# A change to a kernel

A Trainium2 kernel in raw Bass. Each change is traced through the code before it is run; then its result is given, and at the end why.

## The inputs

From the reference program:

~~~python
kernel_name = 'mk_decoder_postln_d1_seqx_r8_88abc5'
~~~

The reference program's inputs, by name, type and shape:

~~~text
x: float32 [4, 256, 256]
ctx_2048: float32 [4, 256, 256]
L0_attn_w_qkv: float32 [768, 256]
L0_attn_w_o: float32 [256, 256]
L0_xattn_Wh: float32 [2, 128, 128]
L0_xattn_wg_w: float32 [256, 256]
L0_xattn_wo_w: float32 [256, 256]
L0_xattn_gn_gamma: float32 [256]
L0_xattn_gn_beta: float32 [256]
L0_ffn_A: float32 [64, 16, 256]
L0_ffn_B: float32 [64, 256, 16]
L0_ffn_W: float32 [256, 256]
L0_ffn_bias: float32 [256]
~~~

## The kernel

This version passes the check below. Parts that the changes do not touch are left out, as marked.

~~~python
from contextlib import ExitStack
import concourse.bass as bass
from concourse import mybir
F32 = mybir.dt.float32
F32R = mybir.dt.float32r
BF16 = mybir.dt.bfloat16
U32 = mybir.dt.uint32
ALU = mybir.AluOpType
ACT = mybir.ActivationFunctionType
AX = mybir.AxisListType
P = 128
B, S, D = 4, 256, 256
KD = D // P
QT = S // P
NH, HD = 16, 16
XH = 2
EXP, RANK, TOPK = 64, 16, 4
ER = EXP * RANK
NEG = -3.0e38
HI = 3 * HD
HM = HI + 2
HB = 8
SG = 6
W_QK, W_V, W_O, W_H, W_G, W_O2, W_F = 0, 1024, 1536, 2048, 2304, 2816, 3328
W_N = 3840
W_CHUNKS = ((W_QK, W_V), (W_V, W_O), (W_O, W_N))
VW = 32
FFN_TILES = B * QT
def ffn_tile(u):
    q = u // 2
    return 2 * (q % 2) + u % 2, q // 2
def schedule():
    def norm(kind, n):
        return [(kind, n), ("pow", kind, n), ("norm", kind, n)]
    steps = [("xs", 0), ("qk", 0), ("xs", 1), ("v", 0), ("wr",), ("qk", 1), ("v", 1)]
    for g in range(SG):
        steps.append(("s", 0, g))
        if g == 2:
            steps.append(("xs", 2))
    steps += [("nm", 0), ("mt", 0)]
    for i in range(B):
        if i + 2 < B:
            steps.append(("qk", i + 2))
        if i >= 1:
            steps.append(("o", i - 1))
        for g in range(SG):
            if i + 1 < B:
                steps.append(("s", i + 1, g))
            steps.append(("t", i, g))
            if i >= 1 and g == 1:
                steps.append(("at", i - 1))
            if i >= 1 and g == 2:
                steps += [("wo", i - 1)] + norm("n1", i - 1)
            if g == 3 and i + 3 < B:
                steps.append(("xs", i + 3))
            if i >= 1 and g == 4:
                steps.append(("xt", i - 1))
        if i + 1 < B:
            steps.append(("nm", i + 1))
        if i >= 1:
            steps += [("gate", i - 1), ("xq", i - 1)]
        if i + 2 < B:
            steps.append(("v", i + 2))
        steps.append(("ot", i))
        if i + 1 < B:
            steps.append(("mt", i + 1))
    L = B - 1
    steps += [("o", L), ("cs", 0), ("cs", 1), ("at", L), ("xk", 0), ("wo", L)] + norm("n1", L)
    steps += [("xk", 1), ("xv", 0), ("xv", 1), ("xt", L), ("gate", L), ("xq", L), ("ab", 0), ("ab", 1), ("sx", 0),
              ("sx", 1), ("ra", 0), ("ra", 1), ("ab", 2), ("ab", 3),
              ("ox", 0), ("gs", 0), ("pow", "gs", 0), ("ox", 1), ("gs", 1), ("pow", "gs", 1), ("ga", 0, 0), ("ga", 0, 1),
              ("yt", 0), ("ga", 0, 2), ("ga", 0, 3), ("w2", 0), ("yt", 1)] + norm("n2", 0)
    steps += [("ga", 1, 0), ("ga", 1, 1), ("w2", 1), ("x2t", 0)] + norm("n2", 1)
    steps += [("yt", 2), ("ga", 1, 2), ("ga", 1, 3), ("ve", 0), ("w2", 2), ("x2t", 1), ("route", 0)] + norm("n2", 2)
    steps += [("pick", 0), ("yt", 3), ("ve", 1), ("sum", 0), ("spread", 0), ("w2", 3), ("x2t", 2), ("route", 1)]
    steps += norm("n2", 3) + [("pick", 1)]
    for u in range(2, FFN_TILES + 2):
        steps.append(("zt", u - 2))
        if u >= 3:
            steps.append(("norm", "n3", u - 3))
        if u < FFN_TILES:
            steps.append(("ve", u))
        if u == 2:
            steps.append(("x2t", 3))
        if u - 1 < FFN_TILES:
            steps += [("sum", u - 1), ("spread", u - 1)]
        if u < FFN_TILES:
            steps += [("route", u), ("pick", u)]
        steps += [("d", u - 2), ("n3", u - 2), ("pow", "n3", u - 2)]
    steps.append(("norm", "n3", FFN_TILES - 1))
    return steps
STEPS = schedule()
WIDE_SLOTS, NARROW_SLOTS = 3, 2
WIDE = [k for k in STEPS if k[0] in ("qk", "s", "t", "ot", "xk", "xv", "ox", "ve", "zt")]
NARROW = [k for step in STEPS for k in ([("o", step[1], t) for t in range(QT)] if step[0] == "o" else [step])
          if k[0] in ("v", "mt", "o", "at", "wo", "xt", "gate", "xq", "sx", "yt", "w2", "x2t", "d")]
SLOT = {k: n % WIDE_SLOTS for n, k in enumerate(WIDE)}
SLOT.update({k: n % NARROW_SLOTS for n, k in enumerate(NARROW)})
BEFORE = {k: WIDE[n - WIDE_SLOTS] for n, k in enumerate(WIDE) if n >= WIDE_SLOTS}
BEFORE.update({k: NARROW[n - NARROW_SLOTS] for n, k in enumerate(NARROW) if n >= NARROW_SLOTS})
NORMS = [k for k in STEPS if k[0] in ("n1", "gs", "n2", "n3")]
NORM_NO = {k: n for n, k in enumerate(NORMS)}
SETS = 3
SUMS = [k for k in NORMS if k[0] != "gs"]
SUM_NO = {k: n for n, k in enumerate(SUMS)}
def decoder_layer(nc, x, xT, cT, w, aT, bT, gam, bet, bias, decay, out):
    with ExitStack() as ctx:
        def sb(name, shape, dt=F32, stack=ctx):
            return stack.enter_context(nc.sbuf_tensor(name, shape, dt))
        def sem(name):
            return ctx.enter_context(nc.semaphore(name))
# ... lines 112 to 116 left out
        w_raw = sb("w_raw", [P, 4096])
        w_h = sb("w_h", [P, W_N], F32R)
        w_l = sb("w_l", [P, W_N], F32R)
        resid = sb("resid", [P, B, QT, D])
        act_raw = sb("act_raw", [P, KD, B * S])
        x1T_h = sb("x1T_h", [P, KD, S], F32R)
        x1T_l = sb("x1T_l", [P, KD, S], F32R)
        xq_h = sb("xq_h", [P, XH, B, S], F32R)
        xq_l = sb("xq_l", [P, XH, B, S], F32R)
        gb = sb("gb", [P, B, QT, D])
        gg = sb("gg", [P, B, QT, D])
# ... lines 128 to 139 left out
        aT_h = sb("aT_h", [P, KD, S], F32R)
        aT_l = sb("aT_l", [P, KD, S], F32R)
# ... lines 142 to 144 left out
        qk_h = sb("qk_h", [P, 4, S], F32R, att)
        qk_l = sb("qk_l", [P, 4, S], F32R, att)
        q_st = sb("q_st", [P, NH, S], F32R, att)
        k_st = sb("k_st", [P, NH, S], F32R, att)
        vs = [sb(f"vs{i}", [P, QT, NH, VW], F32, att) for i in range(2)]
        probs = sb("probs", [P, SG, 1024], F32, att)
        nm = sb("nm", [P, QT, NH], F32, att)
# ... lines 152 to 156 left out
        ea_l = sb("ea_l", [P, KD, ER], F32R)
        eb_h = sb("eb_h", [P, ER // P, D], F32R)
        eb_l = sb("eb_l", [P, ER // P, D], F32R)
        yT_h, yT_l = aT_h, aT_l
        ret = ExitStack()
        cT_h = sb("cT_h", [P, KD, B * S], F32R, ret)
        cT_l = sb("cT_l", [P, KD, B * S], F32R, ret)
# ... lines 164 to 177 left out
        n2 = sb("n2", [P, EXP])
# ... lines 179 to 181 left out
        route = [sb(f"route{i}", [P, EXP]) for i in range(2)]
# ... lines 183 to 187 left out
        wide_ps = [ctx.enter_context(nc.psum_tensor(f"wide{i}", [P, 1024], F32)) for i in range(WIDE_SLOTS)]
        narrow_ps = [ctx.enter_context(nc.psum_tensor(f"narrow{i}", [P, 512], F32)) for i in range(NARROW_SLOTS)]
        def wide(*key):
            return wide_ps[SLOT[key]]
        def narrow(*key):
            return narrow_ps[SLOT[key]]
        def flat(v):
            return v.rearrange("p k s -> p (k s)")
# ... lines 196 to 199 left out
        stacked = [sem(f"stacked{i}") for i in range(2)]
# ... lines 201 to 204 left out
        w_hi = [sem(f"w_hi{n}") for n in range(3)]
        w_lo = [sem(f"w_lo{n}") for n in range(3)]
        xT_hi, xT_lo, cT_hi, cT_lo, ab_hi, ab_lo = (sem(n) for n in ("xT_hi", "xT_lo", "cT_hi", "cT_lo", "ab_hi", "ab_lo"))
        full = {k: sem("pe_" + k) for k in ("qk", "v", "s", "mt", "t", "ot", "o", "at", "wo", "xt", "gate", "xq", "xk",
                                            "xv", "sx", "ox", "yt", "w2", "x2t", "ve", "zt", "d")}
        hi = {k: sem(k + "_hi") for k in ("qk", "at", "xt", "xq", "xk", "xv", "yt", "x2t", "zt")}
        lo = {k: sem(k + "_lo") for k in ("qk", "at", "xt", "xq", "xk", "xv", "yt", "x2t", "zt")}
        v_copied, maxed, nm_hi, nm_lo, nmT_copied, exped, cut_done, oT_copied, rden_done, attn_done = (
            sem(n) for n in ("v_copied", "maxed", "nm_hi", "nm_lo", "nmT_copied", "exped", "cut_done", "oT_copied",
                             "rden_done", "attn_done"))
# ... lines 215 to 218 left out
        abs_done, decayed, rA_hi, rA_lo, y_mul, y_done = (sem(n) for n in (
            "abs_done", "decayed", "rA_hi", "rA_lo", "y_mul", "y_done"))
# ... lines 221 to 242 left out
        def norm_tiles(key):
            return {"n1": 2, "gs": 4, "n2": 2, "n3": 1}[key[0]]
        def over(old):
            return normed[old[0]], norm_tiles(old) * (old[1] + 1)
        block = ctx.enter_context(nc.Block())
        @block.sync
        def _(sp):
            sp.dma_start(act_raw[:, :, 0:S], xT[:, :, 0:S]).then_inc(ld_x[0], 16)
            for b in range(1, B):
                sp.dma_start(act_raw[:, :, b * S:(b + 1) * S], xT[:, :, b * S:(b + 1) * S]).then_inc(ld_x[b], 16)
            for n, (dst, src) in enumerate(((gam_b, gam), (bet_b, bet), (bias_b, bias))):
                sp.dma_start(dst[:], src).then_inc(ld_vec[n], 16)
            sp.dma_start(resid[:], x).then_inc(ld_res, 16)
            def stack_scores(b):
                sp.wait_ge(hi["qk"], b + 1)
                sp.wait_ge(lo["qk"], b + 1)
                if b < 2:
                    sp.wait_ge(ones_ready, 2)
                else:
                    sp.wait_ge(full["t"], SG * (b - 1))
                for n, (q, k) in enumerate(((qk_h, qk_h), (qk_h, qk_l), (qk_l, qk_h))):
                    rows = slice(64 * (b % 2) + HD * n, 64 * (b % 2) + HD * (n + 1))
                    sp.dma_start(q_st[rows].bitcast(F32), q[:, 0:2, :].bitcast(F32)).then_inc(stacked[b % 2], 16)
                    sp.dma_start(k_st[rows].bitcast(F32), k[:, 2:4, :].bitcast(F32)).then_inc(stacked[b % 2], 16)
            def stack_max(b):
                sp.wait_ge(nmT_copied, b + 1)
                if b >= 2:
                    sp.wait_ge(full["t"], SG * (b - 1))
                row = 64 * (b % 2) + HI
                sp.dma_start(q_st[row:row + 2].bitcast(F32), nmT[:].bitcast(F32)).then_inc(nm_stacked[b % 2], 16)
            def after_wr():
                sp.wait_ge(w_lo[2], 1)
                sp.wait_ge(w_lo[1], 1)
                sp.wait_ge(w_lo[0], 1)
                sp.dma_start(w_raw[:, 0:2048], aT).then_inc(ld_a, 16)
                sp.dma_start(w_raw[:, 2048:4096], bT).then_inc(ld_b, 16)
            def after_split_x():
                sp.wait_ge(xT_lo, B)
                sp.dma_start(act_raw[:], cT).then_inc(ld_c, 16)
            def load_decay():
                sp.wait_ge(full["o"], 2 * B)
                sp.dma_start(dec[:], decay).then_inc(ld_dec, 16)
            def store(u):
                b, t = ffn_tile(u)
                sp.wait_ge(normed["n3"], u + 1)
                sp.dma_start(out[:, b, t, :], res[u % 2][:]).then_inc(stored[u % 2], 16)
            for step in STEPS:
                k, n = step[0], step[1:]
                if k == "qk":
                    stack_scores(*n)
                    if n[0] == 1:
                        after_wr()
                    if n[0] == B - 1:
                        after_split_x()
                elif k == "mt":
                    stack_max(*n)
                elif step == ("cs", 0):
# ... lines 300 to 302 left out
            for i in range(2):
                sp.wait_ge(stored[i], 16 * (FFN_TILES // 2))
        @block.scalar
        def _(act):
            for n, (a, b) in enumerate(W_CHUNKS):
                act.dma_start(w_raw[:, a:b], w[:, a:b]).then_inc(ld_w[n], 16)
            def w_split(n):
                a, b = W_CHUNKS[n]
                act.wait_ge(ld_w[n], 16)
                act.activation(w_h[:, a:b], w_raw[:, a:b], ACT.Copy).then_inc(w_hi[n], 1)
            def split_x(b):
                act.wait_ge(ld_x[b], 16)
                if b >= 2:
                    act.wait_ge(full["qk"], b - 1)
                    act.wait_ge(full["v"], b - 1)
                act.activation(xT_h[b % 2][:], act_raw[:, :, b * S:(b + 1) * S], ACT.Copy).then_inc(xT_hi, 1)
                if b < 2:
                    w_split(b)
            def split_hi(kind, n, dst, src):
                act.wait_ge(full[kind], n + 1)
                act.activation(dst, src, ACT.Copy).then_inc(hi[kind], 1)
            def qk(b):
                if b >= 1:
                    act.wait_ge(stacked[(b - 1) % 2], 96 * ((b - 1) // 2 + 1))
                split_hi("qk", b, qk_h[:], wide("qk", b)[:].rearrange("p (m s) -> p m s", m=4))
            def v(b):
                act.wait_ge(full["v"], b + 1)
                if b < 2:
                    act.wait_ge(v_ones, b + 1)
                else:
                    act.wait_ge(full["ot"], b - 1)
                act.activation(vs[b % 2][:].rearrange("p t h e -> p (t h) e")[:, :, 0:HD],
                               narrow("v", b)[:].rearrange("p (n d) -> p n d", d=HD), ACT.Copy)\
                   .then_inc(v_copied, 1)
            def mt(b):
                act.wait_ge(full["mt"], b + 1)
                if b >= 1:
                    act.wait_ge(nm_stacked[(b - 1) % 2], 16 * ((b - 1) // 2 + 1))
                act.activation(nmT[:], narrow("mt", b)[0:2 * NH, 0:S], ACT.Copy).then_inc(nmT_copied, 1)
            def t(b, g):
                act.wait_ge(full["t"], SG * b + g + 1)
                if b >= 1:
                    act.wait_ge(full["ot"], b)
                act.activation(probs[:, g, :], wide("t", b, g)[:], ACT.Exp, scale=HD ** -0.5).then_inc(exped, 1)
            def ot(b):
                act.wait_ge(full["ot"], b + 1)
                if b >= 1:
                    act.wait_ge(full["o"], 2 * b)
                act.activation(flat(oT[:]), wide("ot", b)[:], ACT.Copy).then_inc(oT_copied, 1)
            def at(b):
                if b >= 1:
                    act.wait_ge(full["wo"], b)
                split_hi("at", b, flat(aT_h[:]), narrow("at", b)[:])
            def xt(b):
                if b >= 1:
                    act.wait_ge(full["xq"], b)
                split_hi("xt", b, flat(x1T_h[:]), narrow("xt", b)[:])
            def gate(b):
                act.wait_ge(full["gate"], b + 1)
                act.activation(flat(gb[:, b]), narrow("gate", b)[:], ACT.Relu).then_inc(gated, 1)
            def xq(b):
                split_hi("xq", b, xq_h[:, :, b, :], narrow("xq", b)[:].rearrange("p (h s) -> p h s", h=XH))
            def split_context(c):
                if c == 0:
                    act.wait_ge(ld_c, 16)
                    act.wait_ge(full["o"], 2 * B)
                    act.activation(ones_r[:], ident[:], ACT.Copy, scale=0.0, bias=1.0).then_inc(ones_r_ready, 1)
                v_ = slice(c * 512, c * 512 + 512)
                act.activation(cT_h[:, :, v_], act_raw[:, :, v_], ACT.Copy).then_inc(cT_hi, 1)
            def xk(c):
                split_hi("xk", c, xk_h[:, :, c * 512:c * 512 + 512], wide("xk", c)[:].rearrange("p (h s) -> p h s", h=XH))
            def xv(c):
                act.wait_ge(full["xv"], c + 1)
                for n in range(2):
                    act.activation(xv_h[:, :, :, 2 * c + n, :],
                                   wide("xv", c)[:, n * 512:n * 512 + 512].rearrange("p (t h e) -> p t h e", t=QT, h=XH),
                                   ACT.Copy).then_inc(hi["xv"], 1)
            def experts_hi(n):
                act.wait_ge((ld_a, ld_b)[n // 2], 16)
                dst = ea_h[:, n] if n < 2 else flat(eb_h[:, 4 * n - 8:4 * n - 4])
                act.activation(dst, w_raw[:, n * 1024:(n + 1) * 1024], ACT.Copy).then_inc(ab_hi, 1)
            def sx(h):
                act.wait_ge(full["sx"], h + 1)
                act.activation(mag[:, h], narrow("sx", h)[:, 0:384], ACT.Abs).then_inc(abs_done, 1)
            def normalise(key, j, dst, src):
                i = NORM_NO[key] % SETS
                act.wait_ge(shift_done, NORM_NO[key] + 1)
                act.activation(dst, src, ACT.Identity, bias=shift[i][:, j:j + 1], scale=rstd[i][:, j:j + 1])\
                   .then_inc(normed[key[0]], 1)
            def norm(kind, n):
                for j in range(norm_tiles((kind, n))):
                    src = pre[SUM_NO[kind, n] % 2][:, j]
                    if kind == "n1":
                        dst = resid[:, n, j]
                    elif kind == "n2":
                        b, tt = ffn_tile(2 * n + j)
                        dst = resid[:, b, tt]
                    else:
                        if n >= 2:
                            act.wait_ge(stored[n % 2], 16 * (n // 2))
                        dst = res[n % 2][:]
                    normalise((kind, n), j, dst, src)
            def ga(tt, b):
                if B * tt + b >= 2:
                    act.wait_ge(y_mul, B * tt + b - 1)
                o = wide("ox", tt)[:].rearrange("p (h b e) -> p b h e", h=XH, b=B)[:, b]
                normalise(("gs", tt), b, attn[:, b % 2].rearrange("p (h e) -> p h e", h=XH), o)
            def yt(q):
                if q >= 1:
                    act.wait_ge(full["w2"], q)
                split_hi("yt", q, flat(yT_h[:]), narrow("yt", q)[:])
            def x2t(q):
                act.wait_ge(full["ox"], 2)
                split_hi("x2t", q, flat(x2T_h[:, q]), narrow("x2t", q)[:])
            def ve(u):
                act.wait_ge(full["ve"], u + 1)
                act.wait_ge(y_done, 2 * B)
                if u >= 1:
                    act.wait_ge(n2_done, u)
                act.activation(sq[:], wide("ve", u)[:], ACT.Square).then_inc(squared, 1)
                if u >= 2:
                    act.wait_ge(v_done, u - 1)
                act.activation(vc[u % 2][:], wide("ve", u)[:], ACT.Copy, scale=1.0 / TOPK ** 2).then_inc(vc_done, 1)
            def zt(u):
                if u >= 1:
                    act.wait_ge(full["d"], u)
                split_hi("zt", u, flat(zT_h[:]), wide("zt", u)[:])
            parts = {"xs": split_x, "wr": lambda: w_split(2), "qk": qk, "v": v, "mt": mt, "t": t, "ot": ot, "at": at,
                     "norm": norm, "xt": xt, "gate": gate, "xq": xq, "cs": split_context, "xk": xk, "xv": xv,
                     "ab": experts_hi, "sx": sx, "ga": ga, "yt": yt, "x2t": x2t, "ve": ve, "zt": zt}
            for step in STEPS:
# ... lines 434 to 436 left out
        def _(pool):
# ... lines 438 to 454 left out
            for i in range(2):
                pool.memset(k_st[64 * i + 32:64 * i + 64].bitcast(F32), 1.0).then_inc(ones_ready, 1)
                pool.wait_ge(ones_ready, i + 1)
            def low(dst, src, high, s):
                pool.tensor_tensor(dst, src, high.bitcast(F32), ALU.subtract).then_inc(s, 1)
            def wr():
                a, b = W_CHUNKS[2]
                pool.wait_ge(w_hi[2], 1)
                low(w_l[:, a:b], w_raw[:, a:b], w_h[:, a:b], w_lo[2])
            def cut(b, g):
                pool.wait_ge(exped, SG * b + g + 1)
                v = probs[:, g, :].rearrange("p (h q) -> p h q", q=S if g < 4 else P)[:, :, 0:P]
                pool.affine_select(out=v, in_=v, pattern=[[0, 4 if g < 4 else 8], [1, P]], compare_op=ALU.is_ge,
                                   fill=0.0, base=0, channel_multiplier=-1).then_inc(cut_done, 1)
            def power(key):
                no, n = NORM_NO[key], norm_tiles(key)
                i = no % SETS
                pool.wait_ge(var_done, no + 1)
                pool.tensor_tensor(rstd[i][:, 0:n], var_eps[i][:, 0:n], neg_half[:, 0:n], ALU.pow).then_inc(rstd_done, 1)
                pool.wait_ge(neg_done, no + 1)
                pool.wait_ge(rstd_done, no + 1)
                pool.tensor_tensor(shift[i][:, 0:n], neg_mean[i][:, 0:n], rstd[i][:, 0:n], ALU.mult)\
                    .then_inc(shift_done, 1)
            def gate(b):
                pool.wait_ge(gated, b + 1)
                if b == 0:
                    pool.wait_ge(ld_vec[0], 16)
                    pool.wait_ge(ld_vec[1], 16)
                pool.tensor_tensor(gg[:, b], gb[:, b], gam_b[:].unsqueeze(1).broadcast_to([P, QT, D]), ALU.mult)\
                    .then_inc(gg_done, 1)
                pool.wait_ge(gg_done, b + 1)
                pool.tensor_tensor(gb[:, b], gb[:, b], bet_b[:].unsqueeze(1).broadcast_to([P, QT, D]), ALU.mult)\
                    .then_inc(gb_done, 1)
            def experts_lo(n):
                pool.wait_ge(ab_hi, n + 1)
                dst, high = (ea_l[:, n], ea_h[:, n]) if n < 2 else (
                    flat(v_[:, 4 * n - 8:4 * n - 4]) for v_ in (eb_l, eb_h))
                low(dst, w_raw[:, n * 1024:(n + 1) * 1024], high, ab_lo)
            def ga(tt, b):
                pool.wait_ge(y_mul, B * tt + b + 1)
                pool.tensor_tensor(gg[:, b, tt], gg[:, b, tt], gb[:, b, tt], ALU.add).then_inc(y_done, 1)
            def add_bias(q):
                pool.wait_ge(full["x2t"], q + 1)
                if q == 0:
                    pool.wait_ge(ld_vec[2], 16)
                for j in range(2):
                    b, tt = ffn_tile(2 * q + j)
                    pool.tensor_tensor(resid[:, b, tt], resid[:, b, tt], bias_b[:], ALU.add).then_inc(biased, 1)
            def pick(u):
                pool.wait_ge(routed, u + 1)
                pool.wait_ge(vc_done, u + 1)
                v = vc[u % 2][:].rearrange("p (a r) -> p a r", r=RANK)
                pool.tensor_tensor(v, v, route[u % 2][:].unsqueeze(2).broadcast_to([P, EXP, RANK]), ALU.mult)\
                    .then_inc(picked, 1)
            def spread(u):
                pool.wait_ge(v_done, u + 1)
                if u >= 2:
                    pool.wait_ge(full["zt"], u - 1)
                pool.tensor_tensor(z[u % 2][:].rearrange("p (a r) -> p a r", r=RANK),
                                   route[u % 2][:].unsqueeze(2).broadcast_to([P, EXP, RANK]),
                                   vr[u % 2][:].unsqueeze(1).broadcast_to([P, EXP, RANK]), ALU.mult).then_inc(z_done, 1)
            parts = {"wr": wr, "t": cut, "pow": lambda *key: power(key), "gate": gate, "ab": experts_lo, "ga": ga, "x2t": add_bias, "pick": pick,
                     "spread": spread}
            for step in STEPS:
                if step[0] in parts:
                    parts[step[0]](*step[1:])
        @block.vector
        def _(dve):
            count = {"added": 0, "stat": 0, "mv": 0}
            def low(dst, src, high, s):
                dve.tensor_tensor(dst, src, high.bitcast(F32), ALU.subtract).then_inc(s, 1)
            def split_lo(kind, n, dst, src, high):
                dve.wait_ge(hi[kind], n + 1)
                low(dst, src, high, lo[kind])
            def w_low(n):
                a, b = W_CHUNKS[n]
                dve.wait_ge(w_hi[n], 1)
                low(w_l[:, a:b], w_raw[:, a:b], w_h[:, a:b], w_lo[n])
            def split_x(b):
                dve.wait_ge(xT_hi, b + 1)
                low(xT_l[b % 2][:], act_raw[:, :, b * S:(b + 1) * S], xT_h[b % 2][:], xT_lo)
                if b < 2:
                    w_low(b)
            def qk(b):
                split_lo("qk", b, qk_l[:], wide("qk", b)[:].rearrange("p (m s) -> p m s", m=4), qk_h[:])
            def row_max(b, g):
                dve.wait_ge(full["s"], SG * b + g + 1)
                if g < 2:
                    dst, keys = nm[:, 0, 8 * g:8 * g + 8], P
                else:
                    dst, keys = nm[:, 1, 4 * (g - 2):4 * (g - 2) + 4], S
                if b >= 1 and g == 0:
                    dve.wait_ge(nm_lo, b)
                dve.tensor_reduce(dst, wide("s", b, g)[:].rearrange("p (h k) -> p h k", k=keys), AX.X, ALU.max,
                                  negate=True).then_inc(maxed, 1)
            def split_max(b):
                dve.wait_ge(maxed, SG * (b + 1))
                if b >= 1:
                    dve.wait_ge(full["mt"], b)
                dve.tensor_copy(nm_hl[:, :, 0, :], nm[:]).then_inc(nm_hi, 1)
                dve.wait_ge(nm_hi, b + 1)
                low(nm_hl[:, :, 1, :], nm[:], nm_hl[:, :, 0, :], nm_lo)
# ... lines 557 to 581 left out
            def add_stats(key, psum, old):
                i, n = SUM_NO[key] % 2, norm_tiles(key)
                if SUM_NO[key] >= 2:
                    dve.wait_ge(*over(SUMS[SUM_NO[key] - 2]))
                dve.tensor_tensor(pre[i][:, 0:n], psum, old, ALU.add).then_inc(added, 1)
                count["added"] += 1
                dve.wait_ge(added, count["added"])
                statistics(key, [pre[i][:, j] for j in range(n)], 1e-5)
            def at(b):
                split_lo("at", b, flat(aT_l[:]), narrow("at", b)[:], flat(aT_h[:]))
            def n1(b):
                dve.wait_ge(full["wo"], b + 1)
                if b == 0:
                    dve.wait_ge(ld_res, 16)
                add_stats(("n1", b), narrow("wo", b)[:].rearrange("p (t d) -> p t d", t=QT), resid[:, b])
            def xt(b):
                split_lo("xt", b, flat(x1T_l[:]), narrow("xt", b)[:], flat(x1T_h[:]))
            def xq(b):
                split_lo("xq", b, xq_l[:, :, b, :], narrow("xq", b)[:].rearrange("p (h s) -> p h s", h=XH),
                         xq_h[:, :, b, :])
            def split_context(c):
                v = slice(c * 512, c * 512 + 512)
                dve.wait_ge(cT_hi, c + 1)
                low(cT_l[:, :, v], act_raw[:, :, v], cT_h[:, :, v], cT_lo)
            def xk(c):
                v = slice(c * 512, c * 512 + 512)
                split_lo("xk", c, xk_l[:, :, v], wide("xk", c)[:].rearrange("p (h s) -> p h s", h=XH), xk_h[:, :, v])
            def xv(c):
                for n in range(2):
                    b = 2 * c + n
                    split_lo("xv", b, xv_l[:, :, :, b, :],
                             wide("xv", c)[:, n * 512:n * 512 + 512].rearrange("p (t h e) -> p t h e", t=QT, h=XH),
                             xv_h[:, :, :, b, :])
            def retention_weights(h):
                if h == 0:
                    dve.wait_ge(ld_dec, 16)
                dve.wait_ge(abs_done, h + 1)
                dve.tensor_tensor(mag[:, h], mag[:, h], dec[:, h], ALU.mult).then_inc(decayed, 1)
                dve.wait_ge(decayed, h + 1)
                dve.tensor_scalar(rA_h[:, h], mag[:, h], 1.0, None, ALU.max).then_inc(rA_hi, 1)
                dve.wait_ge(rA_hi, h + 1)
                dve.scalar_tensor_tensor(out=rA_l[:, h], in0=mag[:, h], scalar=1.0, in1=rA_h[:, h].bitcast(F32),
                                         op0=ALU.max, op1=ALU.subtract).then_inc(rA_lo, 1)
            def gs(t):
                dve.wait_ge(full["ox"], t + 1)
                v = wide("ox", t)[:].rearrange("p (h b e) -> p b h e", h=XH, b=B)
                statistics(("gs", t), [v[:, b] for b in range(B)], 1e-3)
            def ga(t, b):
                dve.wait_ge(normed["gs"], B * t + b + 1)
                dve.wait_ge(gb_done, b + 1)
                dve.tensor_tensor(gg[:, b, t], gg[:, b, t], attn[:, b % 2], ALU.mult).then_inc(y_mul, 1)
            def yt(q):
                split_lo("yt", q, flat(yT_l[:]), narrow("yt", q)[:], flat(yT_h[:]))
            def n2_(q):
                t, b0 = q // 2, 2 * (q % 2)
                dve.wait_ge(full["w2"], q + 1)
                add_stats(("n2", q), narrow("w2", q)[:].rearrange("p (t d) -> p t d", t=2), resid[:, b0:b0 + 2, t])
            def x2t(q):
                split_lo("x2t", q, flat(x2T_l[:, q]), narrow("x2t", q)[:], flat(x2T_h[:, q]))
            def route_tile(u):
# ... lines 642 to 657 left out
            def sum_picked(u):
                dve.wait_ge(picked, u + 1)
                if u >= 2:
                    dve.wait_ge(z_done, u - 1)
                dve.tensor_reduce(vr[u % 2][:], vc[u % 2][:].rearrange("p (a r) -> p r a", r=RANK), AX.X, ALU.add)\
                   .then_inc(v_done, 1)
            def zt(u):
                split_lo("zt", u, flat(zT_l[:]), wide("zt", u)[:], flat(zT_h[:]))
            def n3(u):
                b, t = ffn_tile(u)
                dve.wait_ge(full["d"], u + 1)
                dve.wait_ge(biased, u + 1)
                add_stats(("n3", u), narrow("d", u)[:, 0:D].unsqueeze(1), resid[:, b, t:t + 1])
            parts = {"xs": split_x, "qk": qk, "s": row_max, "nm": split_max, "o": o, "at": at, "n1": n1, "xt": xt,
                     "xq": xq, "cs": split_context, "xk": xk, "xv": xv, "ra": retention_weights, "gs": gs, "ga": ga,
                     "yt": yt, "n2": n2_, "x2t": x2t, "route": route_tile, "sum": sum_picked, "zt": zt, "n3": n3}
            for step in STEPS:
# ... lines 675 to 677 left out
        def _(pe):
            def take(*key):
                if key in BEFORE:
                    pe.wait_ge(*released(BEFORE[key]))
            def three(dst, wh, wl, xh, xl, start, stop):
                pe.matmul(dst, wh, xh, start=start, stop=False)
                pe.matmul(dst, wh, xl, start=False, stop=False)
                return pe.matmul(dst, wl, xh, start=False, stop=stop)
            def qk(b):
                take("qk", b)
                pe.wait_ge(xT_lo, b + 1)
                if b == 0:
                    pe.wait_ge(w_lo[0], 1)
                for m in range(4):
                    for k in range(KD):
                        c = W_QK + k * 512 + m * P
                        mm = three(wide("qk", b)[:, m * S:(m + 1) * S], w_h[:, c:c + P], w_l[:, c:c + P],
                                   xT_h[b % 2][:, k], xT_l[b % 2][:, k], k == 0, k == KD - 1)
                mm.then_inc(full["qk"], 1)
            def by_weights(kind, n, xh, xl, col):
                take(kind, n)
                for t in range(2):
                    for k in range(KD):
                        c = col + k * D
                        mm = three(narrow(kind, n)[:, t * D:(t + 1) * D], xh[:, k, t * P:(t + 1) * P],
                                   xl[:, k, t * P:(t + 1) * P], w_h[:, c:c + D], w_l[:, c:c + D], k == 0, k == KD - 1)
                mm.then_inc(full[kind], 1)
            def v(b):
                if b == 0:
                    pe.wait_ge(w_lo[1], 1)
                by_weights("v", b, xT_h[b % 2], xT_l[b % 2], W_V)
# ... lines 709 to 725 left out
            def mt(b):
                take("mt", b)
                pe.wait_ge(nm_lo, b + 1)
                for t in range(QT):
                    mm = pe.transpose(narrow("mt", b)[0:2 * NH, t * P:(t + 1) * P],
                                      nm_hl[:, t].rearrange("p a h -> p (a h)").bitcast(F32), ident[:])
                mm.then_inc(full["mt"], 1)
            def t(b, g):
                take("t", b, g)
                if g == 0:
                    pe.wait_ge(nm_stacked[b % 2], 16 * (b // 2 + 1))
                rows = slice(64 * (b % 2), 64 * (b % 2) + HM)
                kt, heads, q0 = (0, range(4 * g, 4 * g + 4), 0) if g < 4 else (1, range(8 * g - 32, 8 * g - 24), P)
                for n, h in enumerate(heads):
                    mm = pe.matmul(wide("t", b, g)[:, n * (S - q0):(n + 1) * (S - q0)], k_st[rows, h, kt * P:(kt + 1) * P],
                                   q_st[rows, h, q0:S], start=True, stop=True)
                mm.then_inc(full["t"], 1)
# ... lines 743 to 758 left out
            def o(b):
                pe.wait_ge(oT_copied, b + 1)
                for t in range(QT):
                    take("o", b, t)
                    for g in range(4):
                        mm = pe.transpose(narrow("o", b, t)[:, g * P:(g + 1) * P], oT[:, g, t * P:(t + 1) * P], ident[:])
                    mm.then_inc(full["o"], 1)
            def turn(kind, n, tiles):
                take(kind, n)
                for k in range(KD):
                    for t in range(2):
                        mm = pe.transpose(narrow(kind, n)[:, k * S + t * P:k * S + (t + 1) * P],
                                          tiles[t][:, k * P:(k + 1) * P], ident[:])
                mm.then_inc(full[kind], 1)
            def at(b):
                pe.wait_ge(attn_done, 2 * b + 2)
                turn("at", b, [attn[:, t] for t in range(QT)])
            def wo(b):
                pe.wait_ge(lo["at"], b + 1)
                if b == 0:
                    pe.wait_ge(w_lo[2], 1)
                by_weights("wo", b, aT_h, aT_l, W_O)
            def xt(b):
                pe.wait_ge(normed["n1"], 2 * b + 2)
                turn("xt", b, [resid[:, b, t] for t in range(QT)])
            def gate(b):
                pe.wait_ge(lo["xt"], b + 1)
                by_weights("gate", b, x1T_h, x1T_l, W_G)
            def xq(b):
                take("xq", b)
                for h in range(XH):
                    c = W_H + h * P
                    mm = three(narrow("xq", b)[:, h * S:(h + 1) * S], w_h[:, c:c + P], w_l[:, c:c + P],
                               x1T_h[:, h], x1T_l[:, h], True, True)
                mm.then_inc(full["xq"], 1)
            def xk(c):
                take("xk", c)
                pe.wait_ge(cT_lo, c + 1)
                for h in range(XH):
                    w0 = W_H + h * P
                    mm = three(wide("xk", c)[:, h * 512:(h + 1) * 512], w_h[:, w0:w0 + P], w_l[:, w0:w0 + P],
                               cT_h[:, h, c * 512:(c + 1) * 512], cT_l[:, h, c * 512:(c + 1) * 512], True, True)
                mm.then_inc(full["xk"], 1)
            def xv(c):
                take("xv", c)
                for n in range(4):
                    s0 = c * 512 + n * P
                    for h in range(XH):
                        w0 = W_H + h * P
                        mm = three(wide("xv", c)[:, n * 256 + h * P:n * 256 + (h + 1) * P], cT_h[:, h, s0:s0 + P],
                                   cT_l[:, h, s0:s0 + P], w_h[:, w0:w0 + P], w_l[:, w0:w0 + P], True, True)
                mm.then_inc(full["xv"], 1)
# ... lines 811 to 822 left out
            def ox(t):
# ... lines 824 to 826 left out
                for h in range(XH):
# ... lines 828 to 834 left out
                    else:
                        mm = three(dst, rA_h[:, h, 256:384], rA_l[:, h, 256:384], v1h, v1l, False, True)
                mm.then_inc(full["ox"], 1)
            def yt(q):
                t_, b0 = q // 2, 2 * (q % 2)
                pe.wait_ge(y_done, B * t_ + b0 + 2)
                turn("yt", q, [gg[:, b0 + j, t_] for j in range(2)])
            def w2(q):
                pe.wait_ge(lo["yt"], q + 1)
                by_weights("w2", q, yT_h, yT_l, W_O2)
            def x2t(q):
                t_, b0 = q // 2, 2 * (q % 2)
                pe.wait_ge(normed["n2"], 2 * q + 2)
                turn("x2t", q, [resid[:, b0 + j, t_] for j in range(2)])
            def ve(u):
                q, j = u // 2, u % 2
                take("ve", u)
                pe.wait_ge(lo["x2t"], q + 1)
                if u == 0:
                    pe.wait_ge(ab_lo, 2)
                for c in range(2):
                    for k in range(KD):
                        mm = three(wide("ve", u)[:, c * 512:(c + 1) * 512], x2T_h[:, q, k, j * P:(j + 1) * P],
                                   x2T_l[:, q, k, j * P:(j + 1) * P], ea_h[:, k, c * 512:(c + 1) * 512],
                                   ea_l[:, k, c * 512:(c + 1) * 512], k == 0, k == KD - 1)
                mm.then_inc(full["ve"], 1)
            def zt(u):
                take("zt", u)
                pe.wait_ge(z_done, u + 1)
                for k in range(ER // P):
                    mm = pe.transpose(wide("zt", u)[:, k * P:(k + 1) * P], z[u % 2][:, k * P:(k + 1) * P], ident[:])
                mm.then_inc(full["zt"], 1)
# ... lines 867 to 898 left out
def kernel(x, ctx_2048, L0_attn_w_qkv, L0_attn_w_o, L0_xattn_Wh, L0_xattn_wg_w, L0_xattn_wo_w, L0_xattn_gn_gamma,
# ... lines 900 to 903 left out
    def rows(a):
        a = np.asarray(a)
        return a.reshape(a.shape[0] // P, P, a.shape[1]).transpose(1, 0, 2)
    def flat(a):
        return a.reshape(P, -1)
    def heads(a):
        return np.asarray(a).reshape(HB, 2, HD, D).transpose(1, 2, 0, 3).reshape(D, D)
# ... lines 911 to 928 left out
    args = [nc.dram_tensor(k, v.shape, mybir.dt.from_np(v.dtype), kind="ExternalInput").ap() for k, v in arrays.items()]
    args.append(nc.dram_tensor("out_dram", (P, B, QT, D), F32, kind="ExternalOutput").ap())
# ... lines 931 to 935 left out
~~~

## The check

Each version is built for the chip and then run in the instruction-level simulator with its race detector on. The run must end, and the outputs must be finite and agree with the reference within bounds. A version can fail by a data race, a semaphore race, a deadlock, NaN or inf, wrong values, a read of memory that it has not written, or a refusal by the build. The simulator fills memory that was never written with NaN and refuses most reads of bytes that still belong to an earlier tile. The race detector takes semaphore waits and drains, with what follows from them, as order. Queue order serves between TensorE's matmuls and transposes, except in the row-tile case below; on another engine it does not order a compute instruction's write after an earlier compute instruction's read, whatever the distance. It also counts as data races, when nothing orders them, two engines on one PSUM bank and 32-partition quadrant, reads included; two matmuls from different row tiles of one tiling mode into one bank and quadrant; and two Pool instructions in which different Q7 cores both read or both write the same 16 partitions, the cores being counted from each operand's start partition. A wait on an engine's compute instruction covers its earlier compute instructions. Most reads of SBUF or PSUM bytes last written under another tensor's name are refused, padding included.

## Change 1, to the kernel above

~~~diff
--- before.py
+++ after.py
@@ -30,58 +30,55 @@
     q = u // 2
     return 2 * (q % 2) + u % 2, q // 2
 def schedule():
-    def norm(kind, n):
-        return [(kind, n), ("pow", kind, n), ("norm", kind, n)]
-    steps = [("xs", 0), ("qk", 0), ("xs", 1), ("v", 0), ("wr",), ("qk", 1), ("v", 1)]
-    for g in range(SG):
-        steps.append(("s", 0, g))
-        if g == 2:
-            steps.append(("xs", 2))
-    steps += [("nm", 0), ("mt", 0)]
+    steps = [("xs", 0), ("ws", 0), ("ws", 1), ("qk", 0), ("stack", 0), ("xs", 1), ("v", 0), ("qk", 1), ("stack", 1),
+             ("v", 1), ("xs", 2)]
+    steps += [("s", 0, g) for g in range(SG)] + [("nm", 0), ("s", 1, 0), ("s", 1, 1), ("mt", 0), ("ws", 2)]
     for i in range(B):
+        for g in range(SG):
+            if g == 0 and i + 2 < B:
+                steps.append(("qk", i + 2))
+            steps.append(("t", i, g))
+            if i + 1 < B and g + 2 < SG:
+                steps.append(("s", i + 1, g + 2))
+            if i + 1 < B and g == 3:
+                steps.append(("nm", i + 1))
+            if i >= 1:
+                steps += {0: [("o", i - 1)], 1: [("at", i - 1)], 2: [("wo", i - 1), ("n1", i - 1), ("pow", "n1", i - 1)],
+                          4: [("norm", "n1", i - 1)]}.get(g, [])
+            if g == 2 and i + 3 < B:
+                steps.append(("xs", i + 3))
+        if i + 1 < B:
+            steps.append(("mt", i + 1))
         if i + 2 < B:
-            steps.append(("qk", i + 2))
+            steps.append(("stack", i + 2))
+        if i == 0:
+            steps += [("le",), ("lc",)]
         if i >= 1:
-            steps.append(("o", i - 1))
-        for g in range(SG):
-            if i + 1 < B:
-                steps.append(("s", i + 1, g))
-            steps.append(("t", i, g))
-            if i >= 1 and g == 1:
-                steps.append(("at", i - 1))
-            if i >= 1 and g == 2:
-                steps += [("wo", i - 1)] + norm("n1", i - 1)
-            if g == 3 and i + 3 < B:
-                steps.append(("xs", i + 3))
-            if i >= 1 and g == 4:
-                steps.append(("xt", i - 1))
-        if i + 1 < B:
-            steps.append(("nm", i + 1))
-        if i >= 1:
-            steps += [("gate", i - 1), ("xq", i - 1)]
+            steps.append(("xt", i - 1))
         if i + 2 < B:
             steps.append(("v", i + 2))
         steps.append(("ot", i))
-        if i + 1 < B:
-            steps.append(("mt", i + 1))
+        if i >= 1:
+            steps += [("xq", i - 1), ("gate", i - 1)]
+        if i + 2 < B:
+            steps += [("s", i + 2, 0), ("s", i + 2, 1)]
     L = B - 1
-    steps += [("o", L), ("cs", 0), ("cs", 1), ("at", L), ("xk", 0), ("wo", L)] + norm("n1", L)
-    steps += [("xk", 1), ("xv", 0), ("xv", 1), ("xt", L), ("gate", L), ("xq", L), ("ab", 0), ("ab", 1), ("sx", 0),
-              ("sx", 1), ("ra", 0), ("ra", 1), ("ab", 2), ("ab", 3),
-              ("ox", 0), ("gs", 0), ("pow", "gs", 0), ("ox", 1), ("gs", 1), ("pow", "gs", 1), ("ga", 0, 0), ("ga", 0, 1),
-              ("yt", 0), ("ga", 0, 2), ("ga", 0, 3), ("w2", 0), ("yt", 1)] + norm("n2", 0)
-    steps += [("ga", 1, 0), ("ga", 1, 1), ("w2", 1), ("x2t", 0)] + norm("n2", 1)
-    steps += [("yt", 2), ("ga", 1, 2), ("ga", 1, 3), ("ve", 0), ("w2", 2), ("x2t", 1), ("route", 0)] + norm("n2", 2)
-    steps += [("pick", 0), ("yt", 3), ("ve", 1), ("sum", 0), ("spread", 0), ("w2", 3), ("x2t", 2), ("route", 1)]
-    steps += norm("n2", 3) + [("pick", 1)]
+    steps += [("o", L), ("at", L), ("cs", 0), ("wo", L), ("n1", L), ("xk", 0), ("pow", "n1", L), ("cs", 1), ("ab", 0),
+              ("xv", 0), ("norm", "n1", L), ("xt", L), ("xk", 1), ("xq", L), ("xv", 1), ("gate", L), ("ab", 1),
+              ("sx", 0), ("sx", 1), ("ra", 0), ("ra", 1), ("ab", 2), ("ox", 0), ("gs", 0), ("pow", "gs", 0), ("ox", 1),
+              ("gs", 1), ("pow", "gs", 1), ("ab", 3)]
+    steps += [("ga", 0, b) for b in range(B)]
+    steps += [("yt", 0), ("yt", 1), ("w2", 0), ("n2", 0), ("pow", "n2", 0)] + [("ga", 1, b) for b in range(B)]
+    steps += [("w2", 1), ("n2", 1), ("pow", "n2", 1), ("yt", 2), ("norm", "n2", 0), ("yt", 3), ("x2t", 0), ("w2", 2),
+              ("n2", 2), ("pow", "n2", 2), ("norm", "n2", 1), ("w2", 3), ("x2t", 1), ("n2", 3), ("pow", "n2", 3),
+              ("ve", 0), ("route", 0), ("pick", 0), ("norm", "n2", 2), ("ve", 1), ("x2t", 2), ("sum", 0), ("spread", 0),
+              ("route", 1), ("pick", 1), ("norm", "n2", 3), ("x2t", 3)]
     for u in range(2, FFN_TILES + 2):
         steps.append(("zt", u - 2))
         if u >= 3:
             steps.append(("norm", "n3", u - 3))
         if u < FFN_TILES:
             steps.append(("ve", u))
-        if u == 2:
-            steps.append(("x2t", 3))
         if u - 1 < FFN_TILES:
             steps += [("sum", u - 1), ("spread", u - 1)]
         if u < FFN_TILES:
@@ -157,7 +154,7 @@
         ea_l = sb("ea_l", [P, KD, ER], F32R)
         eb_h = sb("eb_h", [P, ER // P, D], F32R)
         eb_l = sb("eb_l", [P, ER // P, D], F32R)
-        yT_h, yT_l = aT_h, aT_l
+        yT_h, yT_l = (aT_h, x1T_h), (aT_l, x1T_l)
         ret = ExitStack()
         cT_h = sb("cT_h", [P, KD, B * S], F32R, ret)
         cT_l = sb("cT_l", [P, KD, B * S], F32R, ret)
@@ -255,28 +252,29 @@
             sp.dma_start(resid[:], x).then_inc(ld_res, 16)
             def stack_scores(b):
                 sp.wait_ge(hi["qk"], b + 1)
-                sp.wait_ge(lo["qk"], b + 1)
                 if b < 2:
                     sp.wait_ge(ones_ready, 2)
                 else:
                     sp.wait_ge(full["t"], SG * (b - 1))
-                for n, (q, k) in enumerate(((qk_h, qk_h), (qk_h, qk_l), (qk_l, qk_h))):
-                    rows = slice(64 * (b % 2) + HD * n, 64 * (b % 2) + HD * (n + 1))
-                    sp.dma_start(q_st[rows].bitcast(F32), q[:, 0:2, :].bitcast(F32)).then_inc(stacked[b % 2], 16)
-                    sp.dma_start(k_st[rows].bitcast(F32), k[:, 2:4, :].bitcast(F32)).then_inc(stacked[b % 2], 16)
+                base, signal = 64 * (b % 2), stacked[b % 2]
+                for n, (stack, part) in enumerate(((q_st, qk_h[:, 0:2]), (k_st, qk_h[:, 2:4]), (q_st, qk_h[:, 0:2]),
+                                                   (k_st, qk_h[:, 2:4]), (k_st, qk_l[:, 2:4]), (q_st, qk_l[:, 0:2]))):
+                    if n == 4:
+                        sp.wait_ge(lo["qk"], b + 1)
+                    row = base + HD * (0, 0, 1, 2, 1, 2)[n]
+                    sp.dma_start(stack[row:row + HD].bitcast(F32), part.bitcast(F32)).then_inc(signal, 16)
             def stack_max(b):
                 sp.wait_ge(nmT_copied, b + 1)
                 if b >= 2:
                     sp.wait_ge(full["t"], SG * (b - 1))
                 row = 64 * (b % 2) + HI
                 sp.dma_start(q_st[row:row + 2].bitcast(F32), nmT[:].bitcast(F32)).then_inc(nm_stacked[b % 2], 16)
-            def after_wr():
-                sp.wait_ge(w_lo[2], 1)
-                sp.wait_ge(w_lo[1], 1)
-                sp.wait_ge(w_lo[0], 1)
+            def load_experts():
+                for n in range(3):
+                    sp.wait_ge(w_lo[n], 1)
                 sp.dma_start(w_raw[:, 0:2048], aT).then_inc(ld_a, 16)
                 sp.dma_start(w_raw[:, 2048:4096], bT).then_inc(ld_b, 16)
-            def after_split_x():
+            def load_context():
                 sp.wait_ge(xT_lo, B)
                 sp.dma_start(act_raw[:], cT).then_inc(ld_c, 16)
             def load_decay():
@@ -288,12 +286,12 @@
                 sp.dma_start(out[:, b, t, :], res[u % 2][:]).then_inc(stored[u % 2], 16)
             for step in STEPS:
                 k, n = step[0], step[1:]
-                if k == "qk":
+                if k == "stack":
                     stack_scores(*n)
-                    if n[0] == 1:
-                        after_wr()
-                    if n[0] == B - 1:
-                        after_split_x()
+                elif k == "le":
+                    load_experts()
+                elif k == "lc":
+                    load_context()
                 elif k == "mt":
                     stack_max(*n)
                 elif step == ("cs", 0):
@@ -316,8 +314,6 @@
                     act.wait_ge(full["qk"], b - 1)
                     act.wait_ge(full["v"], b - 1)
                 act.activation(xT_h[b % 2][:], act_raw[:, :, b * S:(b + 1) * S], ACT.Copy).then_inc(xT_hi, 1)
-                if b < 2:
-                    w_split(b)
             def split_hi(kind, n, dst, src):
                 act.wait_ge(full[kind], n + 1)
                 act.activation(dst, src, ACT.Copy).then_inc(hi[kind], 1)
@@ -408,15 +404,14 @@
                 o = wide("ox", tt)[:].rearrange("p (h b e) -> p b h e", h=XH, b=B)[:, b]
                 normalise(("gs", tt), b, attn[:, b % 2].rearrange("p (h e) -> p h e", h=XH), o)
             def yt(q):
-                if q >= 1:
-                    act.wait_ge(full["w2"], q)
-                split_hi("yt", q, flat(yT_h[:]), narrow("yt", q)[:])
+                if q >= 2:
+                    act.wait_ge(full["w2"], q - 1)
+                split_hi("yt", q, flat(yT_h[q % 2][:]), narrow("yt", q)[:])
             def x2t(q):
                 act.wait_ge(full["ox"], 2)
                 split_hi("x2t", q, flat(x2T_h[:, q]), narrow("x2t", q)[:])
             def ve(u):
                 act.wait_ge(full["ve"], u + 1)
-                act.wait_ge(y_done, 2 * B)
                 if u >= 1:
                     act.wait_ge(n2_done, u)
                 act.activation(sq[:], wide("ve", u)[:], ACT.Square).then_inc(squared, 1)
@@ -427,7 +422,7 @@
                 if u >= 1:
                     act.wait_ge(full["d"], u)
                 split_hi("zt", u, flat(zT_h[:]), wide("zt", u)[:])
-            parts = {"xs": split_x, "wr": lambda: w_split(2), "qk": qk, "v": v, "mt": mt, "t": t, "ot": ot, "at": at,
+            parts = {"xs": split_x, "ws": w_split, "qk": qk, "v": v, "mt": mt, "t": t, "ot": ot, "at": at,
                      "norm": norm, "xt": xt, "gate": gate, "xq": xq, "cs": split_context, "xk": xk, "xv": xv,
                      "ab": experts_hi, "sx": sx, "ga": ga, "yt": yt, "x2t": x2t, "ve": ve, "zt": zt}
             for step in STEPS:
@@ -457,10 +452,11 @@
                 pool.wait_ge(ones_ready, i + 1)
             def low(dst, src, high, s):
                 pool.tensor_tensor(dst, src, high.bitcast(F32), ALU.subtract).then_inc(s, 1)
-            def wr():
-                a, b = W_CHUNKS[2]
-                pool.wait_ge(w_hi[2], 1)
-                low(w_l[:, a:b], w_raw[:, a:b], w_h[:, a:b], w_lo[2])
+            def w_low(n):
+                if n == 2:
+                    a, b = W_CHUNKS[n]
+                    pool.wait_ge(w_hi[n], 1)
+                    low(w_l[:, a:b], w_raw[:, a:b], w_h[:, a:b], w_lo[n])
             def cut(b, g):
                 pool.wait_ge(exped, SG * b + g + 1)
                 v = probs[:, g, :].rearrange("p (h q) -> p h q", q=S if g < 4 else P)[:, :, 0:P]
@@ -490,9 +486,6 @@
                 dst, high = (ea_l[:, n], ea_h[:, n]) if n < 2 else (
                     flat(v_[:, 4 * n - 8:4 * n - 4]) for v_ in (eb_l, eb_h))
                 low(dst, w_raw[:, n * 1024:(n + 1) * 1024], high, ab_lo)
-            def ga(tt, b):
-                pool.wait_ge(y_mul, B * tt + b + 1)
-                pool.tensor_tensor(gg[:, b, tt], gg[:, b, tt], gb[:, b, tt], ALU.add).then_inc(y_done, 1)
             def add_bias(q):
                 pool.wait_ge(full["x2t"], q + 1)
                 if q == 0:
@@ -513,7 +506,7 @@
                 pool.tensor_tensor(z[u % 2][:].rearrange("p (a r) -> p a r", r=RANK),
                                    route[u % 2][:].unsqueeze(2).broadcast_to([P, EXP, RANK]),
                                    vr[u % 2][:].unsqueeze(1).broadcast_to([P, EXP, RANK]), ALU.mult).then_inc(z_done, 1)
-            parts = {"wr": wr, "t": cut, "pow": lambda *key: power(key), "gate": gate, "ab": experts_lo, "ga": ga, "x2t": add_bias, "pick": pick,
+            parts = {"ws": w_low, "t": cut, "pow": lambda *key: power(key), "gate": gate, "ab": experts_lo, "x2t": add_bias, "pick": pick,
                      "spread": spread}
             for step in STEPS:
                 if step[0] in parts:
@@ -527,14 +520,13 @@
                 dve.wait_ge(hi[kind], n + 1)
                 low(dst, src, high, lo[kind])
             def w_low(n):
-                a, b = W_CHUNKS[n]
-                dve.wait_ge(w_hi[n], 1)
-                low(w_l[:, a:b], w_raw[:, a:b], w_h[:, a:b], w_lo[n])
+                if n < 2:
+                    a, b = W_CHUNKS[n]
+                    dve.wait_ge(w_hi[n], 1)
+                    low(w_l[:, a:b], w_raw[:, a:b], w_h[:, a:b], w_lo[n])
             def split_x(b):
                 dve.wait_ge(xT_hi, b + 1)
                 low(xT_l[b % 2][:], act_raw[:, :, b * S:(b + 1) * S], xT_h[b % 2][:], xT_lo)
-                if b < 2:
-                    w_low(b)
             def qk(b):
                 split_lo("qk", b, qk_l[:], wide("qk", b)[:].rearrange("p (m s) -> p m s", m=4), qk_h[:])
             def row_max(b, g):
@@ -630,8 +622,10 @@
                 dve.wait_ge(normed["gs"], B * t + b + 1)
                 dve.wait_ge(gb_done, b + 1)
                 dve.tensor_tensor(gg[:, b, t], gg[:, b, t], attn[:, b % 2], ALU.mult).then_inc(y_mul, 1)
+                dve.wait_ge(y_mul, B * t + b + 1)
+                dve.tensor_tensor(gg[:, b, t], gg[:, b, t], gb[:, b, t], ALU.add).then_inc(y_done, 1)
             def yt(q):
-                split_lo("yt", q, flat(yT_l[:]), narrow("yt", q)[:], flat(yT_h[:]))
+                split_lo("yt", q, flat(yT_l[q % 2][:]), narrow("yt", q)[:], flat(yT_h[q % 2][:]))
             def n2_(q):
                 t, b0 = q // 2, 2 * (q % 2)
                 dve.wait_ge(full["w2"], q + 1)
@@ -668,7 +662,7 @@
                 dve.wait_ge(full["d"], u + 1)
                 dve.wait_ge(biased, u + 1)
                 add_stats(("n3", u), narrow("d", u)[:, 0:D].unsqueeze(1), resid[:, b, t:t + 1])
-            parts = {"xs": split_x, "qk": qk, "s": row_max, "nm": split_max, "o": o, "at": at, "n1": n1, "xt": xt,
+            parts = {"xs": split_x, "ws": w_low, "qk": qk, "s": row_max, "nm": split_max, "o": o, "at": at, "n1": n1, "xt": xt,
                      "xq": xq, "cs": split_context, "xk": xk, "xv": xv, "ra": retention_weights, "gs": gs, "ga": ga,
                      "yt": yt, "n2": n2_, "x2t": x2t, "route": route_tile, "sum": sum_picked, "zt": zt, "n3": n3}
             for step in STEPS:
@@ -841,7 +835,7 @@
                 turn("yt", q, [gg[:, b0 + j, t_] for j in range(2)])
             def w2(q):
                 pe.wait_ge(lo["yt"], q + 1)
-                by_weights("w2", q, yT_h, yT_l, W_O2)
+                by_weights("w2", q, yT_h[q % 2], yT_l[q % 2], W_O2)
             def x2t(q):
                 t_, b0 = q // 2, 2 * (q % 2)
                 pe.wait_ge(normed["n2"], 2 * q + 2)
~~~

### Trace

1. Hunks, in order.
 - `schedule()`: new step kinds `ws`, `stack`, `le`, `lc`; qk, s, t, nm, mt, xt, xq, gate, ab, yt, ga, n2 and x2t move. It alters WIDE, NARROW, SLOT, BEFORE and NORM_NO; among the moves, xq now precedes gate.
 - `yT_h, yT_l` become pairs (aT, x1T).
 - `stack_scores`: six DMAs reordered, the `lo["qk"]` wait before the fifth; q_st, k_st, `stacked`.
 - `load_experts`, `load_context`: own steps; w_raw, act_raw.
 - ACT `split_x` and DVE `split_x` lose the weight split; `ws` takes it.
 - ACT `yt` waits `full["w2"]` at q-1; `ve` loses its `y_done` wait.
 - Pool `w_low(2)` replaces `wr`; Pool `ga` goes.
 - DVE `w_low` for n<2; `ga` gains the gb add; `yt` and PE `w2` index q % 2.

2. stack_scores. Rows are `base + HD * (0, 0, 1, 2, 1, 2)[n]`: q_st gets qh at 0, qh at 16, ql at 32; k_st gets kh at 0, kh at 32, kl at 16. That equals the old pairing (qh,kh), (qh,kl), (ql,kh). Six increments of 16 give 96, the value ACT `qk` expects. The ql and kl DMAs come after the `lo["qk"]` wait. Closed.

3. Could the split step order hang? For b=2, ACT `qk(2)` waits `stacked[1] >= 96`. SP issues stack(1) before mt(0), needing only hi and lo of qk(1), so it arrives. ACT `qk(3)`, at i=1 g=0, waits `stacked[0] >= 192`; stack(2) ends iteration 0 and waits `full["t"] >= 6`, met by t(0,5). `load_context` waits xT_lo 4; xs(3) sits at i=0 g=2 and needs qk and v counts of 2. No cycle.

4. Maxima: s(1,0) follows nm(0) on DVE and waits `nm_lo` 1; s(2,0) follows nm(1), placed at i=0 g=3, and waits 2. nm(1) waits `full["mt"] >= 1`, and mt(0) is earlier. Closed.

5. Weights: ACT does xs0, ws0, ws1 and then qk0; DVE mirrors it; Pool does n=2. PE `qk(0)` waits w_lo[0], `v(0)` w_lo[1], `wo(0)` w_lo[2]. Each w_lo gets one increment from one engine. Closed.

6. x1T is the buffer whose reader order changed. Producer: ACT `xt(b)` writes x1T_h through split_hi, DVE `xt(b)` then writes x1T_l and increments `lo["xt"]`. Old reader order was gate then xq: `pe.wait_ge(lo["xt"], b + 1)` in `gate` came first. Now the steps are `[("xq", i - 1), ("gate", i - 1)]`. PE `xq` contains only `take("xq", b)` and then `three(..., x1T_h[:, h], x1T_l[:, h], True, True)`. Does take supply the missing order?

7. take waits for the key two places back in NARROW. At i=1 the order ends xt(0), v(3), xq(0), so BEFORE[xq 0] is xt(0). Its release is presumably `lo["xt"]` (the body of `released` is left out). That trip would be covered.

8. At i=2, `i + 2 < B` is 4 < 4, false, so no v step. NARROW runs wo(1), mt(3), xt(1), xq(1), gate(1). BEFORE[xq 1] is mt(3), whose PSUM is freed by the nmT copy, `nmT_copied`. On ACT the order is t(2,5), mt(3), xt(1): the mt copy comes before the x1T write, so that wait says nothing about xt(1). Between xt(1) and xq(1) PE has only ot(2). Its lines are left out; its slot predecessor in WIDE (s(3,5), t(2,4), t(2,5), ot(2)) is s(3,5), a DVE maximum ahead of DVE xt(1). What ot(2) visibly needs, probs cuts and vs, also lies ahead of xt(1) on ACT.

9. So PE transposes xt(1) into PSUM, runs ot(2), and starts xq(1) on x1T_h and x1T_l, while ACT can still be waiting for `full["xt"] >= 2` before writing x1T_h and DVE follows with x1T_l. Nothing printed orders those writes before these reads. Engines are separate queues; the Trainium skill's architecture page says they run in parallel and meet only through semaphores. The `lo["xt"]` wait comes in gate(1), after the reads.

10. Later trips: at i=3 there is no mt and no v; narrow order is wo(2), xt(2), xq(2), and the slot wait is on wo(2)'s consumer, before xt(2). In the tail, wo(3), xt(3), xk(1) (wide), xq(3) again gives wo(3). Three batches of four are exposed. If the reads come early they take the previous batch's x1T, finite but wrong; the race is there in either case.

11. The opposite direction: gate(b) now reads x1T after `full["xq"]`, while ACT `xt(b+1)` waits `full["xq"] >= b+1`. It also waits `full["xt"] >= b+2`, an instruction after gate(b) on PE; that covers gate's reads. Closed.

12. yT pair: yt(1) overwrites x1T after `full["yt"] >= 2`, later on PE than gate(3). yt(2) overwrites aT after `full["w2"] >= 1`, which is w2(0). Closed. yt(3) waits w2 at 2, likewise.

13. DVE `ga`: the mult waits gb_done, the add waits y_mul at its own count; y_done reaches 8. ACT `ve` lost its y_done wait, but `full["ve"]` comes after PE yt(3), which waits y_done 8. Closed.

14. Pre buffers: n2(2) waits `normed["n2"] >= 2`, and norm n2 0 is earlier on ACT. `statistics` is left out; no guess.

15. Forecast: the strongest fault is the unordered x1T access of step 9, which the race detector should report at xq(1), the earliest of three exposed trips. Wrong values could follow but would be a consequence. Only an unseen wait in PE `ot` on `lo["xt"]` would close it at xq(1), and the xq(3) tail, which has only xk(1) in between, would still be open.

Verdict before the run: it fails with a data race (chance of passing: 5 in 100).

### Result

The version failed with a data race.

~~~text
RaceCondition: Single-core race (core 0)
READ(x1T_h) without proper synchronization with prior op WRITE(x1T_h) which is Activation instruction #52, but this READ is only synchronized with Activation instructions through #51.
Prior Instruction I-264 : ACT Activation wait:S[pe_xt]>=2 out=[dt.float32r@x1T_h_set:[[512, 128], [1, 512]]] in=[dt.float32@narrow1_set:[[512, 128], [1, 512]], 0, 1, 0] func=ActivationFunctionType.Copy  update:S[xt_hi]++1
Current Instruction I-2019 :  PE Matmult wait:S[nmT_copied]>=4 out=[dt.float32@narrow0_set:[[512, 128], [1, 256]]] in=[dt.float32r@x1T_h_set:[[512, 128], [1, 256]], dt.float32r@w_h_set+2048:[[3840, 128], [1, 128]]] start_tensor_calc=True stop_tensor_calc=False tile_size=(128, 128) tile_position=(0, 0) 
~~~

## Trying a fix

Steps 8 and 9 found this. Instruction I-264, waiting `pe_xt` >= 2, is ACT's x1T_h write in `xt(1)`; I-2019, a Matmult waiting `nmT_copied` >= 4, is `xq(1)` behind its slot predecessor `mt(3)`. `xq` must itself wait for `lo["xt"]`, covering x1T_h and x1T_l on every trip.

~~~diff
--- before.py
+++ after.py
@@ -781,4 +781,5 @@
             def xq(b):
                 take("xq", b)
+                pe.wait_ge(lo["xt"], b + 1)
                 for h in range(XH):
                     c = W_H + h * P
~~~

`lo["xt"]` at b + 1 follows the DVE read of x1T_h and write of x1T_l, and that DVE instruction waits for ACT's write, so both operands are ordered in all four batches. ACT and DVE `xt(b)` precede `xq(b)` in STEPS and need no result of it, so no new cycle appears. The slot waits and the later wait in `gate` stay. The remaining risk is a second fault later in the moved tail, where `statistics` and `released` are left out. Chance of passing: 84 in 100.

The patched version passed the check.

The run confirms that the added wait cures the race on the printed check, with no second fault behind it; the patched version was not run on a chip. The wait orders both x1T_h and x1T_l before `xq`, keeps the new order of `xq` and `gate`, and gives up only the unsafe early start. The same wait in `gate` is now redundant, since PE has already passed it in `xq`, and could go.

## Why change 1 failed

The deciding rule, from the message and the check, is that a read on one engine must be ordered after the write on another engine that it uses, by semaphore waits or drains and what follows from them. Before the change `gate` ran ahead of `xq` on PE, so the `lo["xt"]` wait in `gate` covered both readers. A chip is exposed too: the Trainium skill's architecture page says engines run in parallel and unsynchronised access to the same memory is a real hazard. Wrong numbers on a chip: not run.

The trace in hindsight. Steps 6 to 9 decided it. Step 3 has two slips. "needing only hi and lo of qk(1)": `stack_scores(1)` also waits `ones_ready` at 2. "stack(2) ends iteration 0": le, lc, v(2), ot(0), s(2,0) and s(2,1) follow it. Neither changes its conclusion. Step 1 lists NORM_NO among what `schedule()` alters, but the norms keep their order (n1, gs, n2, n3, each counting up), so NORM_NO is unchanged. Step 8 places the probs cuts on ACT; they are Pool instructions that wait for ACT's exponentials, and those do lie ahead of `xt(1)`.

Step 7 guessed the release of xt(0), and step 8 rested on the unprinted lines of PE `ot`; the message confirms the release of mt(3) and that nothing unseen orders xq(1). The exposure of xq(2) and xq(3) in step 10 is not shown by a run of its own. The patched version's wait covers every trip.

To carry over. When a schedule change swaps two readers of one buffer on an engine, check whether the wait for its writer sits in the reader that now comes second. A wait for a PSUM slot covers the input only if the instruction that releases the slot happens to be, or to be ordered after, that input's last write.
